# Recurrent mixing block with cross-attention to a context and two MLPs

A Trainium2 kernel in raw Bass, and a series of changes to it. Each change is traced through the code, then its result is given.

The kernel runs a recurrent time-mix over eight batches in two halves, then a channel-mix, multi-head cross-attention over a context, and MLP stages, with the residual `X` kept in SBUF. Every engine carries a counted semaphore: `done` returns a token, `wait` emits a wait only for a count that the engine has not yet waited for, and each `Stream` counts its DMAs in steps of 16. Operands of the accurate matmuls that start in SBUF are split into a high part by the Scalar engine and a low part by GpSimd, and `mm3` adds three products in PSUM. A `Ring` hands out PSUM banks and makes the Tensor engine wait for the token of each bank's last reader. In cross-attention the last stages of a unit are queued in `last_tail` and issued between the matmuls of the next unit.

## The inputs

The reference program's inputs, by name, type and shape:

~~~text
x: float32 [8, 112, 512]
ctx_2048: float32 [8, 375, 512]
mask_BxS2_ik0: int32 [8, 375]
L0_xattn_ln1_w: float32 [512]
L0_xattn_ln1_b: float32 [512]
L0_xattn_ln2_w: float32 [512]
L0_xattn_ln2_b: float32 [512]
L0_xattn_maa_x: float32 [512]
L0_xattn_maa_w1: float32 [512, 160]
L0_xattn_maa_w2: float32 [5, 32, 512]
L0_xattn_maa_stack: float32 [5, 512]
L0_xattn_time_decay: float32 [512]
L0_xattn_decay_w1: float32 [512, 64]
L0_xattn_decay_w2: float32 [64, 512]
L0_xattn_faaaa: float32 [32, 16]
L0_xattn_Wr: float32 [512, 512]
L0_xattn_Wk: float32 [512, 512]
L0_xattn_Wv: float32 [512, 512]
L0_xattn_Wg: float32 [512, 512]
L0_xattn_Wo: float32 [512, 512]
L0_xattn_gn_w: float32 [512]
L0_xattn_gn_b: float32 [512]
L0_xattn_ffn_maa_k: float32 [512]
L0_xattn_ffn_maa_r: float32 [512]
L0_xattn_ffn_Wk: float32 [512, 512]
L0_xattn_ffn_Wr: float32 [512, 512]
L0_xattn_ffn_Wv: float32 [512, 512]
L1_xattn_ln1_scale: float32 [512]
L1_xattn_ln1_offset: float32 [512]
L1_xattn_wq1: float32 [512, 2048]
L1_xattn_bq1: float32 [2048]
L1_xattn_wk1: float32 [512, 2048]
L1_xattn_bk1: float32 [2048]
L1_xattn_wv1: float32 [512, 2048]
L1_xattn_bv1: float32 [2048]
L1_xattn_wo1: float32 [2048, 512]
L1_xattn_bo1: float32 [512]
L1_xattn_bias_k1: float32 [1, 1, 16, 128]
L1_xattn_bias_v1: float32 [1, 1, 16, 128]
L1_xattn_ln2_scale: float32 [512]
L1_xattn_ln2_offset: float32 [512]
L1_xattn_wq2: float32 [512, 2048]
L1_xattn_bq2: float32 [2048]
L1_xattn_wk2: float32 [512, 2048]
L1_xattn_bk2: float32 [2048]
L1_xattn_wv2: float32 [512, 2048]
L1_xattn_bv2: float32 [2048]
L1_xattn_wo2: float32 [2048, 512]
L1_xattn_bo2: float32 [512]
L1_xattn_bias_k2: float32 [1, 1, 16, 128]
L1_xattn_bias_v2: float32 [1, 1, 16, 128]
L1_xattn_ln_mlp_scale: float32 [512]
L1_xattn_ln_mlp_offset: float32 [512]
L1_xattn_w_fc1: float32 [512, 2048]
L1_xattn_b_fc1: float32 [2048]
L1_xattn_w_fc2: float32 [2048, 512]
L1_xattn_b_fc2: float32 [512]
L2_xattn_q_w: float32 [512, 512]
L2_xattn_q_b: float32 [512]
L2_xattn_kv_w: float32 [512, 1024]
L2_xattn_kv_b: float32 [1024]
L2_xattn_out_w: float32 [512, 512]
L2_xattn_out_b: float32 [512]
L2_xattn_postnorm_w: float32 [512]
L2_xattn_mlp_w1: float32 [512, 2048]
L2_xattn_mlp_b1: float32 [2048]
L2_xattn_mlp_w2: float32 [2048, 512]
L2_xattn_mlp_b2: float32 [512]
L3_xattn_w_q: float32 [512, 512]
L3_xattn_w_k: float32 [512, 512]
L3_xattn_w_v: float32 [512, 512]
L3_xattn_w_o: float32 [512, 512]
L3_xattn_alpha: float32 []
~~~

## The kernel

This version passes the check below. Parts that the changes do not touch are left out, as marked.

~~~python
from contextlib import ExitStack
import numpy as np
import concourse.bass as bass
from concourse import mybir
F32 = mybir.dt.float32
F32R = mybir.dt.float32r
I32 = mybir.dt.int32
ACT = mybir.ActivationFunctionType
ALU = mybir.AluOpType
AX = mybir.AxisListType
P = 128
B, T, D = 8, 112, 512
S = 375
SP = S + 1
C = D // P
NT = B * T
HALF = NT // 2
HB = B // 2
H0, S0 = 32, 16
HK, G = 4, 4
KTILES = [(0, 128), (128, 128), (256, SP - 256)]
KTILES2 = KTILES + [(SP, T)]
SK2 = SP + T
H2, D2 = 16, 32
GAP = -1.0e30
# ... lines 26 to 28 left out
VECTORS = [
# ... lines 30 to 41 left out
NVEC = _n
ROWS = ["bo1", "bo2", "b_fc2", "out_b", "mlp_b2"]
UNIQUE = (["k", "r", "v", "g", "o", "fr", "fk", "fv"]
# ... lines 45 to 49 left out
ORDER = ["k", "r", "v", "g", "o"] + UNIQUE
NSLOT = 4
def build(nc, x_in, ctx_in, ctxT_in, prev_in, s0_in, mask_in, w_in, vec_in, rows_in, bv_in,
# ... lines 53 to 55 left out
    def sem(name):
        return stack.enter_context(nc.semaphore(name))
    class Engine:
        def __init__(self, eng, name):
            self.eng, self.sem, self.count, self.seen = eng, sem(name), 0, {}
        def wait(self, *tokens):
            for token in tokens:
                if token is None:
                    continue
                if isinstance(token, list):
                    self.wait(*token)
                    continue
                s, n = token
                if self.seen.get(s.name, 0) < n:
                    self.eng.wait_ge(s, n)
                    self.seen[s.name] = n
        def done(self, instruction):
            self.count += 1
            instruction.then_inc(self.sem, 1)
            return (self.sem, self.count)
        def last(self):
            return (self.sem, self.count) if self.count else None
# ... lines 78 to 82 left out
    class Stream:
        def __init__(self, name):
            self.sem, self.count = sem(name), 0
        def start(self, dst, src, *after):
            sp.wait((self.sem, self.count) if self.count else None, *after)
            sp.eng.dma_start(dst, src).then_inc(self.sem, 16)
            self.count += 16
            return (self.sem, self.count)
    def sb(name, shape, dt=F32):
        return phase[-1].enter_context(nc.sbuf_tensor(name, shape, dt))
    def new_phase(keep=()):
        tokens = [e.last() for e in (pe, act, dve, pool)] + list(keep)
        for e in (pe, act, dve, pool, sp):
            e.wait(*tokens)
        if len(phase) > 1:
            phase.pop().close()
        phase.append(ExitStack())
        stack.enter_context(phase[-1])
# ... lines 101 to 103 left out
    X = sb("residual", [T, B, D])
# ... lines 105 to 112 left out
    Z = sb("normalised", [T, D])
    row = sb("bias_row", [T, D])
    bank = [stack.enter_context(nc.psum_tensor(f"bank{i}", [P, 512], F32)) for i in range(8)]
    def V(name, i, n=P):
        return vec[0:n, VEC_AT[name][0] + i:VEC_AT[name][0] + i + 1]
    class Ring:
        def __init__(self, banks):
            self.banks, self.free, self.at = banks, {b: None for b in banks}, 0
        def take(self):
            i = self.banks[self.at % len(self.banks)]
            self.at += 1
            pe.wait(self.free[i])
            return i
# ... lines 126 to 141 left out
    def stage_next_weight():
        n = w_state["staged"]
        if n < len(ORDER):
            w_state["loaded"] = w_stream.start(Wraw[:], w_in[UNIQUE.index(ORDER[n])], w_state["raw_free"])
            w_state["staged"] += 1
    def feed_weights():
        n = w_state["split"]
        if n == len(ORDER) or n >= NSLOT and (n - NSLOT) not in w_free:
            return
        slot, free = n % NSLOT, w_free.get(n - NSLOT)
        act.wait(w_state["loaded"], free)
        his, los = [], []
        for c in range(0, C, 2):
            his.append(act.done(nc.scalar.copy(Wh[:, slot, c:c + 2, :], Wraw[:, c:c + 2, :])))
        pool.wait(w_state["loaded"], free)
        for i, c in enumerate(range(0, C, 2)):
            pool.wait(his[i])
            los.append(pool.done(nc.gpsimd.tensor_tensor(
                Wl[:, slot, c:c + 2, :], Wraw[:, c:c + 2, :], Wh[:, slot, c:c + 2, :].bitcast(F32),
                ALU.subtract)))
        w_ready[n] = his + los
        w_state["raw_free"] = his + los
        w_state["split"] += 1
        stage_next_weight()
    w_state["use"] = 0
    class Weight:
        def __init__(self, name):
            self.n = w_state["use"]
            assert ORDER[self.n] == name, (ORDER[self.n], name)
            w_state["use"] += 1
            self.slot = self.n % NSLOT
        def need(self):
            while w_state["split"] <= self.n:
                feed_weights()
            pe.wait(w_ready[self.n])
        def block(self, c, a, n):
            return Wh[:, self.slot, c, a:a + n], Wl[:, self.slot, c, a:a + n]
        def give_up(self):
            w_free[self.n] = [pe.last()]
    def mm3(dst, left, right, first, last):
        nc.tensor.matmul(dst, left[0], right[0], start=first, stop=False)
        nc.tensor.matmul(dst, left[0], right[1], start=False, stop=False)
        return nc.tensor.matmul(dst, left[1], right[0], start=False, stop=last)
# ... lines 185 to 197 left out
    def split_sbuf(src, hi, lo, ready, free=()):
        act.wait(ready, *free)
        t_hi = act.done(nc.scalar.copy(hi, src))
        pool.wait(ready, t_hi, *free)
        t_lo = pool.done(nc.gpsimd.tensor_tensor(lo, src, hi.bitcast(F32), ALU.subtract))
        return [t_hi, t_lo]
    def inverse_root(n, src, eps, ready):
        dve.wait(ready)
        t = dve.done(nc.vector.tensor_scalar(rstd[:, 0:n, 1], src, eps, None, ALU.add))
        pool.wait(t)
        return pool.done(nc.gpsimd.tensor_tensor(rstd[:, 0:n, 0], rstd[:, 0:n, 1], minus_half[:, 0:n], ALU.pow))
    def moments(srcs, ready):
# ... lines 210 to 216 left out
    def turn(ring, z, ready):
        i = ring.take()
        pe.wait(ready)
        for c in range(C):
            m = nc.tensor.transpose(bank[i][:, c * T:(c + 1) * T], z[:, c * P:(c + 1) * P], ident[0:T, 0:T])
        return i, pe.done(m)
    z_read = [None]
    def normalised_turn(ring, src, k, t_root):
        dve.wait(t_root, z_read[0])
        t = dve.done(nc.vector.tensor_scalar(Z[:], src, mv[:, k, 0:1], rstd[:, k, 0:1], ALU.subtract, ALU.mult))
        i, z_read[0] = turn(ring, Z[:], t)
        return i, z_read[0], t
    def norm_steps(ring, b, scale, offset, ready, h_free, t_row, out):
        got = {}
        def start():
            t = moments([X[:, b, :]], [ready()])
            dve.wait(t, z_read[0])
            got["z"] = dve.done(nc.vector.tensor_scalar(Z[:], X[:, b, :], mv[:, 0, 0:1], rstd[:, 0, 0:1],
                                                        ALU.subtract, ALU.mult))
            dve.wait(t_row, got["z"])
            got["x"] = dve.done(nc.vector.tensor_tensor(X[:, b, :], X[:, b, :], row[:], ALU.add))
        def finish():
            i, t = turn(ring, Z[:], got["z"])
            z_read[0] = t
            act.wait(t)
            ts = []
            for c in range(C):
                at = bank[i][:, c * T:(c + 1) * T]
                ts.append(act.done(nc.scalar.activation(at, at, ACT.Identity, scale=V(scale, c), bias=V(offset, c))))
            cols = slice(b * T, (b + 1) * T)
            ts = split_psum(bank[i][:, 0:C * T].rearrange("p (c t) -> p c t", c=C), Hh[:, :, cols], Hl[:, :, cols],
                            ts, [h_free])
            ring.free[i] = ts
            out[b] = ts, got["x"]
        return [start, finish]
    row_stream = Stream("row_loaded")
    def load_row(name, *after):
        return row_stream.start(row[:], rows_in[ROWS.index(name)], *after)
# ... lines 255 to 283 left out
    AB = [ab2[:, 0], ab2[:, 1], tmp[:, 0], tmp[:, 1]]
    YB = [yb2[:, 0], yb2[:, 1], x5[:, 0], x5[:, 1]]
    NB = 4
# ... lines 287 to 295 left out
    def flat(ap):
        return ap.rearrange("p b t -> p (b t)")
    def by_batch(ap):
        return ap.rearrange("p (b t) -> p b t", b=HB)
# ... lines 300 to 303 left out
    last_mix = None
    scratch = {"tmp": [None, None], "x5": [None, None], "mx": [None, None]}
    t_prep = {}
    def prepare(half):
        b0 = half * HB
        t_xn, t_sx = [], []
        got = t_prep[half] = {"xn": t_xn, "sx": t_sx}
        def first():
            got["root"] = moments([X[:, b0 + k, :] for k in range(HB)], [constants] * HB)
        def norm(k):
            i, t, _ = normalised_turn(ring, X[:, b0 + k, :], k, got["root"])
            act.wait(t, last_mix)
            ts = [act.done(nc.scalar.activation(xn[:, c, k, 1:T + 1], bank[i][:, c * T:(c + 1) * T], ACT.Identity,
                                                scale=V("ln1_w", c), bias=V("ln1_b", c))) for c in range(C)]
            ring.free[i] = ts
            t_xn.extend(ts)
        def shift():
            act.wait(consts0, last_mix)
            t_xn.append(act.done(nc.scalar.copy(xn[:, :, :, 0], prev[:, 1, :, b0:b0 + HB])))
            pool.wait(t_xn, last_mix)
            for c in range(C):
                t_sx.append(pool.done(nc.gpsimd.tensor_tensor(sx[:, c], xn[:, c, :, 0:T], xn[:, c, :, 1:T + 1],
                                                              ALU.subtract)))
        def low_rank():
            i1, i2 = ring.take(), ring.take()
            pe.wait(consts0)
            for c in range(C):
                dve.wait(t_xn, t_sx[c], scratch["mx"][c % 2])
                t = dve.done(nc.vector.scalar_tensor_tensor(out=mx[:, c % 2], in0=sx[:, c], scalar=V("maa_x", c),
                                                            in1=xn[:, c, :, 1:T + 1], op0=ALU.mult, op1=ALU.add))
                pe.wait(t)
                nc.tensor.matmul(bank[i1][:, 0:HALF], maa_w1[:, c, 0:P], flat(mx[:, c % 2]), start=c == 0, stop=c == C - 1)
                scratch["mx"][c % 2] = pe.done(nc.tensor.matmul(
                    bank[i2][0:32, 0:HALF], maa_w1[:, c, P:160], flat(mx[:, c % 2]), start=c == 0, stop=c == C - 1))
            act.wait(scratch["mx"][1], last_mix)
            got["th"] = [act.done(nc.scalar.activation(th[:], bank[i1][:, 0:HALF], ACT.Tanh)),
                         act.done(nc.scalar.activation(th4[:], bank[i2][0:32, 0:HALF], ACT.Tanh))]
            ring.free[i1] = ring.free[i2] = got["th"]
        return [first, lambda: norm(0), lambda: norm(1), lambda: norm(2), lambda: norm(3), shift, low_rank]
    def mixed(half, j, k):
        got = t_prep[half]
        out_t = []
        pe.wait(got["th"])
        for c in range(C):
            i = ring.take()
            if j < 4:
                left, right = maa_w2[32 * j:32 * j + 32, c * P:(c + 1) * P], th[32 * j:32 * j + 32, :]
            else:
                left, right = maa_w24[:, c * P:(c + 1) * P], th4[:]
            t = pe.done(nc.tensor.matmul(bank[i][:, 0:HALF], left, right, start=True, stop=True))
            s = c % 2
            dve.wait(t, scratch["tmp"][s], got["sx"])
            t = dve.done(nc.vector.scalar_tensor_tensor(
                out=tmp[:, s, :, 0:T], in0=by_batch(bank[i][:, 0:HALF]), scalar=V(f"maa_{j}", c),
                in1=sx[:, c], op0=ALU.add, op1=ALU.mult))
            ring.free[i] = t
            dve.wait(t, scratch["x5"][s], got["xn"])
            t = dve.done(nc.vector.tensor_tensor(x5[:, s], tmp[:, s, :, 0:T], xn[:, c, :, 1:T + 1], ALU.add))
            scratch["tmp"][s] = t
            ts = split_sbuf(flat(x5[:, s]), Xs[k][0][c], Xs[k][1][c], t, [xs_read[k]])
            scratch["x5"][s] = ts
            out_t.append(ts)
        return out_t
    def project_block(weight, o, k, t_in):
        i = ring.take()
        for c in range(C):
            pe.wait(t_in[c])
            m = mm3(bank[i][:, 0:HALF], weight.block(c, o * P, P), (Xs[k][0][c], Xs[k][1][c]), c == 0, c == C - 1)
        xs_read[k] = t = pe.done(m)
        return i, t
    first_steps = prepare(0)
    first_steps[0]()
    feed_weights()
    for f in first_steps[1:]:
        f()
    dve.wait(consts0)
    t_pick_made = [dve.done(nc.vector.tensor_scalar(pick[:, d, :], heads[:], pick_in[:, d:d + 1], None, ALU.mult))
                   for d in range(S0)]
    t_w0 = dve.done(nc.vector.memset(wT[:, :, :, 0:1], 0.0))
    act.wait(consts0)
    ab_free, yb_free = [None] * NB, [None] * NB
    att_read = None
    for half in range(2):
        b0 = half * HB
        t_in1 = mixed(half, 1, 0)
        feed_weights()
        t_in0 = mixed(half, 0, 1)
        i = ring.take()
        for c in range(C):
            pe.wait(t_in1[c])
            nc.tensor.matmul(bank[i][0:64, 0:HALF], dec_w1[:, c, :], Xs[0][0][c].bitcast(F32), start=c == 0, stop=False)
            m = nc.tensor.matmul(bank[i][0:64, 0:HALF], dec_w1[:, c, :], Xs[0][1][c].bitcast(F32), start=False, stop=c == C - 1)
        xs_read[0] = t = pe.done(m)
        act.wait(t)
        ring.free[i] = t_thd = act.done(nc.scalar.activation(thd[:], bank[i][0:64, 0:HALF], ACT.Tanh))
        t_in3 = mixed(half, 3, 0)
        feed_weights()
        pe.wait(t_thd)
        t_w = []
        for c in range(C):
            i = ring.take()
# ... lines 405 to 409 left out
            act.wait(t)
            t_w.append(act.done(nc.scalar.activation(inner, inner, ACT.Exp, scale=-1.0)))
        t_k, t_r, t_v = [], [], []
        wk = Weight("k")
        wk.need()
        for o in range(C):
            i, t = project_block(wk, o, 1, t_in0)
            act.wait(t)
            ring.free[i] = t = act.done(nc.scalar.copy(flat(kT[:, o]), bank[i][:, 0:HALF]))
            t_k.append(t)
        wk.give_up()
# ... lines 421 to 424 left out
        for o in range(C):
            i, t = project_block(wr, o, 0, t_in3)
            act.wait(t)
            ring.free[i] = t = act.done(nc.scalar.copy(flat(rT[:, o]), bank[i][:, 0:HALF]))
            t_r.append(t)
        wr.give_up()
# ... lines 431 to 443 left out
        for o in range(C):
            s = o % 2
            dve.wait(t_k[o], t_r[o], t_v[o], scratch["tmp"][s], scratch["x5"][s], att_read)
            t = dve.done(nc.vector.scalar_tensor_tensor(out=tmp[:, s, :, 0:T], in0=rT[:, o], scalar=V("u", o), in1=kT[:, o],
                                                        op0=ALU.mult, op1=ALU.mult))
# ... lines 449 to 454 left out
            dve.wait(t1, t2)
            t_att.append(dve.done(nc.vector.tensor_tensor(flat(att[:, o]), flat(att[:, o]), flat(x5[:, s]), ALU.add)))
            scratch["x5"][s] = t_att[-1]
        ab_free[2:4], yb_free[2:4] = scratch["tmp"], scratch["x5"]
        wg = Weight("g")
        sums = []
        t_c, t_g = {}, {}
        t_kv_of, t_y_of = {}, {}
        steps = [(o, d) for o in range(C) for d in range(S0)]
        picked = {}
        var_read = [None, None]
        def spread(n):
            if n < len(steps):
                o, d = steps[n]
                i = pick_ring.take()
                pe.wait(t_v[o], t_pick_made)
                nc.tensor.matmul(bank[i][:, 0:HALF], pick[:, d, :], vh[o], start=True, stop=False)
                picked[n] = i, pe.done(nc.tensor.matmul(bank[i][:, 0:HALF], pick[:, d, :], vl[o], start=False, stop=True))
        def sum_rows(n, t):
            o, d = steps[n]
            j = y_banks[o % 2]
            pe.wait(t)
            if d == 0:
                pe.wait(ring.free.get(j))
            yb_free[n % NB] = t = pe.done(nc.tensor.matmul(
                bank[j][:, 0:HALF], place[:, S0 - 1 - d:S0 - 1 - d + P], flat(YB[n % NB]),
                start=d == 0, stop=d == S0 - 1))
            if d == S0 - 1:
                dve.wait(t, t_att[o])
                ring.free[j] = t_att[o] = dve.done(nc.vector.tensor_tensor(
                    flat(att[:, o]), bank[j][:, 0:HALF], flat(att[:, o]), ALU.add))
        def gate(o):
            wg.need()
            i, t = project_block(wg, o, 1, t_in4)
            act.wait(t, t_kv_of[o])
            ring.free[i] = t_g[o] = act.done(nc.scalar.activation(flat(kT[:, o]), bank[i][:, 0:HALF], ACT.Silu))
        def centre(o):
            i = ring.take()
            pe.wait(t_att[o])
            t = pe.done(nc.tensor.matmul(bank[i][:, 0:HALF], heads[:], flat(att[:, o]), start=True, stop=True))
            dve.wait(t)
            ring.free[i] = t_c[o] = dve.done(nc.vector.scalar_tensor_tensor(
                out=flat(att[:, o]), in0=bank[i][:, 0:HALF], scalar=-1.0 / S0, in1=flat(att[:, o]),
                op0=ALU.mult, op1=ALU.add))
        def variance(o):
            s = o % 2
            pool.wait(t_c[o], scratch["mx"][s])
            t = pool.done(nc.gpsimd.tensor_tensor(flat(mx[:, s]), flat(att[:, o]), flat(att[:, o]), ALU.mult))
            i = ring.take()
            pe.wait(t)
            scratch["mx"][s] = t = pe.done(nc.tensor.matmul(bank[i][:, 0:HALF], heads[:], flat(mx[:, s]), start=True, stop=True))
            dve.wait(t, t_y_of[o])
            ring.free[i] = t_c[o] = dve.done(nc.vector.tensor_scalar(flat(rT[:, o]), bank[i][:, 0:HALF], 1.0 / S0, 1e-5,
                                                                     ALU.mult, ALU.add))
        prep = prepare(1) if half == 0 else []
        ahead, lag = 3, 2
        pick_ring = Ring([0, 1, 2, 3])
        pick_ring.free = ring.free
        ring.banks = [4, 5]
        t_init = {}
        def initial(n):
            if n < len(steps):
                o, d = steps[n]
                act.wait(ab_free[n % NB])
                t_init[n] = act.done(nc.scalar.copy(AB[n % NB][:, :, 0], s0[:, o, d, b0:b0 + HB]))
        for n in range(ahead):
            spread(n)
            if n < 2:
                initial(n)
        for n, (o, d) in enumerate(steps):
            s = n % NB
            spread(n + ahead)
            i, t = picked.pop(n)
            initial(n + 2)
            dve.wait(t, ab_free[s], t_k[o])
            ring.free[i] = t_kv_of[o] = t = dve.done(nc.vector.tensor_tensor(
                AB[s][:, :, 1:T + 1], by_batch(bank[i][:, 0:HALF]), kT[:, o], ALU.mult))
            dve.wait(t, t_init.pop(n), t_w[o])
            t = dve.done(nc.vector.tensor_tensor_scan(flat(AB[s]), flat(wT[:, o]), flat(AB[s]), 0.0, ALU.mult, ALU.add))
            pool.wait(t, yb_free[s], t_r[o])
            ab_free[s] = t_y_of[o] = t = pool.done(nc.gpsimd.tensor_tensor(YB[s], AB[s][:, :, 0:T], rT[:, o], ALU.mult))
            sums.append((n, t))
            if len(sums) > lag:
                sum_rows(*sums.pop(0))
            if o > 0 and d == 4:
                gate(o - 1)
            if o > 0 and d == 7:
                centre(o - 1)
            if o > 0 and d == 10:
                variance(o - 1)
            if prep and d in (2, 12):
                prep.pop(0)()
            if n in (20, 40):
                feed_weights()
# ... lines 549 to 554 left out
        variance(C - 1)
        scratch["tmp"], scratch["x5"] = ab_free[2:4], yb_free[2:4]
        t_gn = []
        for f in prep:
# ... lines 559 to 563 left out
        for o in range(C):
# ... lines 565 to 567 left out
            t = dve.done(nc.vector.scalar_tensor_tensor(out=flat(att[:, o]), in0=flat(att[:, o]), scalar=V("gn_w", o),
                                                        in1=flat(rT[:, o]), op0=ALU.mult, op1=ALU.mult))
            dve.wait(t, t_g[o])
            t = dve.done(nc.vector.scalar_tensor_tensor(out=flat(att[:, o]), in0=flat(att[:, o]), scalar=V("gn_b", o),
                                                        in1=flat(kT[:, o]), op0=ALU.add, op1=ALU.mult))
            t_gn.append(split_sbuf(flat(att[:, o]), Xs[0][0][o], Xs[0][1][o], t, [pe.last()]))
        att_read = t_gn
        wo = Weight("o")
        wo.need()
        for i4 in range(HB):
# ... lines 578 to 583 left out
            dve.wait(t)
            ring.free[i] = dve.done(nc.vector.tensor_tensor(X[:, b0 + i4, :], bank[i][0:T, :], X[:, b0 + i4, :], ALU.add))
        wo.give_up()
        feed_weights()
# ... lines 588 to 605 left out
    def ffn_norm(half):
# ... lines 607 to 617 left out
        t_xn[half] = ts
        pool.wait(ts)
        for c in range(C):
            h = slice(half * HB, half * HB + HB)
# ... lines 622 to 691 left out
    for b in range(B):
# ... lines 693 to 698 left out
        dve.wait(t, t_rr[b], ft[b % 2])
        ring.free[i] = t = dve.done(nc.vector.tensor_tensor(f_tmp[:, b % 2, :], bank[i][0:T, :], rr[:, b, :], ALU.mult))
        pool.wait(t)
        t_x[b] = ft[b % 2] = pool.done(nc.gpsimd.tensor_tensor(X[:, b, :], f_tmp[:, b % 2, :], X[:, b, :], ALU.add))
        if b >= 1:
            lag_steps += norm_steps(ring, b - 1, "a1_s", "a1_o", lambda b=b: t_x[b - 1], h_read, t_row, normed)
        for _ in range(1 if b == 1 else 2):
            if lag_steps:
                lag_steps.pop(0)()
        if b % 3 == 0:
            feed_weights()
    wv.give_up()
    lag_steps.pop(0)()
    new_phase()
    ctx_raw = sb("ctx_raw", [P, C, SP])
# ... lines 714 to 722 left out
    PT = sb("probs_T", [P, HK, 3, T])
    oh = sb("o_hi", [P, HK, T], F32R)
    ol = sb("o_lo", [P, HK, T], F32R)
    bv = sb("v_bias", [P, 2, D])
    mxs = sb("max", [T, HK])
    nb = sb("minus_max", [T, HK])
    ssum = sb("sum", [T, HK])
    rsum = sb("inv_sum", [T, HK])
# ... lines 731 to 735 left out
    def load_ctx(n):
        if n < len(units):
            ctx_loaded[0] = ctx_stream.start(ctx_raw[:], ctxT_in[units[n][2]], ctx_raw_free[0])
    load_ctx(0)
    cx_free, cx_ready = [None, None], [None, None]
    def split_ctx(n):
        if n < len(units):
            s = n % 2
            ts = []
            for c in range(0, C, 2):
                ts += split_sbuf(ctx_raw[:, c:c + 2, :], cxh[:, s, c:c + 2, :], cxl[:, s, c:c + 2, :],
                                 ctx_loaded[0], [cx_free[s]])
            cx_ready[s] = ctx_raw_free[0] = ts
            load_ctx(n + 1)
    split_ctx(0)
    work = Ring([0, 1, 2, 3])
    last_tail = [], norm_steps(work, B - 1, "a1_s", "a1_o", lambda: t_x[B - 1], h_read, t_row, normed)
    t_logit_free = [None] * HK
    free = {"K": None, "V": None, "P": None, "PT": None, "o": None, "q": None, "bv": None, "qg": None}
    def tail(u):
        t_p, t_vs, wo_block, b = u["t_p"], u["t_v"], u["wo"], u["b"]
        t_pt = []
        def transposes(h):
            i = work.take()
            pe.wait(t_p[h])
            for j, (k0, kn) in enumerate(KTILES):
                m = nc.tensor.transpose(bank[i][0:kn, j * T:(j + 1) * T], Pm[:, h, k0:k0 + kn], ident[0:T, 0:T])
            t = pe.done(m)
            e, f = (act, nc.scalar.copy) if h % 2 else (dve, nc.vector.tensor_copy)
            e.wait(t, free["PT"])
            work.free[i] = t2 = e.done(f(PT[:, h].rearrange("p j t -> p (j t)"), bank[i][:, 0:3 * T]))
            t_pt.append(t2)
            if h == HK - 1:
                free["P"] = t
        def values():
            i = work.take()
            pe.wait(t_pt, t_vs)
            for h in range(HK):
                for j, (k0, kn) in enumerate(KTILES):
                    m = nc.tensor.matmul(bank[i][:, h * T:(h + 1) * T], Vt[0:kn, j, h * P:(h + 1) * P],
                                         PT[0:kn, h, j, :], start=j == 0, stop=j == 2)
            t = pe.done(m)
            free["V"] = free["PT"] = t
            ts = split_psum(bank[i][:, 0:HK * T], oh[:].rearrange("p h t -> p (h t)"),
                            ol[:].rearrange("p h t -> p (h t)"), t, [free["o"]])
            work.free[i] = ts
            u["t_o"] = ts
        def outputs():
            i = work.take()
            wo_block.need()
            pe.wait(u["t_o"])
            for h in range(HK):
                m = mm3(bank[i][0:T, :], (oh[:, h, :], ol[:, h, :]), wo_block.block(h, 0, D), h == 0, h == HK - 1)
            free["o"] = t = pe.done(m)
            dve.wait(t, t_x[b])
            work.free[i] = t_x[b] = dve.done(nc.vector.tensor_tensor(X[:, b, :], bank[i][0:T, :], X[:, b, :], ALU.add))
            if b == B - 1:
                wo_block.give_up()
        parts = [[], [lambda: transposes(0)], [lambda: transposes(1)], [lambda: transposes(2), lambda: transposes(3)]]
        rest = [values, outputs]
        if u["norm"] and b > 0:
            start, finish = norm_steps(work, b - 1, *u["norm"], lambda: t_x[b - 1], h_read[(b - 1) // HB], u["t_row"], normed)
            parts[0].append(start)
            parts[2].append(finish)
        if u["norm"] and b == B - 1:
            rest += norm_steps(work, b, *u["norm"], lambda: t_x[b], h_read[b // HB], u["t_row"], normed)
        return parts, rest
    def run_part(u):
        for f in u[0].pop(0) if u[0] else []:
            f()
    def run_rest(u):
        if u[1]:
            u[1].pop(0)()
    n_unit = 0
    h_read = [None, None]
    for layer in (1, 2):
        for g in range(G):
            wq = Weight(f"q{layer}_{g}")
            wk = Weight(f"k{layer}_{g}")
            wv = Weight(f"v{layer}_{g}")
            wo = Weight(f"o{layer}_{g}")
            t_bv = bv_stream.start(bv[:], bv_in[(layer - 1) * G + g], free["bv"])
            wq.need()
            t_q = [[], []]
            def queries(half, h):
                cols = slice(half * HALF, (half + 1) * HALF)
                i = work.take()
                pe.wait([normed[b][0] for b in range(half * HB, half * HB + HB)])
                for c in range(C):
                    m = mm3(bank[i][:, 0:HALF], wq.block(c, h * P, P), (Hh[:, c, cols], Hl[:, c, cols]),
                            c == 0, c == C - 1)
                h_read[half] = t = pe.done(m)
                act.wait(t, free["qg"])
                work.free[i] = t = act.done(nc.scalar.activation(qg[:, h, cols], bank[i][:, 0:HALF], ACT.Identity,
                                                                 bias=V(f"bq{layer}", g * HK + h)))
                t_q[half].append(t)
            for h in range(HK):
                queries(0, h)
                for _ in range((0, 3, 1, 0)[h]):
                    run_part(last_tail)
                if h == 3:
                    run_rest(last_tail)
            feed_weights()
            bk0 = VEC_AT[f"bias_k{layer}"][0] + g * HK
            learned = vec[:, bk0:bk0 + HK]
            t_lk = split_sbuf(learned, Kh[:, :, S], Kl[:, :, S], None, [free["K"]])
            for b in range(B):
                s = n_unit % 2
                cxr = cx_ready[s]
                u = {"b": b, "wo": wo, "t_v": [], "t_p": [], "t_row": t_row,
                     "norm": None if g < G - 1 else ("a2_s", "a2_o") if layer == 1 else ("am_s", "am_o")}
                t_qs = split_sbuf(qg[:, :, b * T:(b + 1) * T], qh[:], ql[:], t_q[b // HB], [free["q"]])
                if b == B - 1:
                    free["qg"] = t_qs
                wk.need()
                pe.wait(cxr)
                t_ks = []
                for h in range(HK):
                    i = work.take()
                    for c in range(C):
                        m = mm3(bank[i][:, 0:SP], wk.block(c, h * P, P), (cxh[:, s, c, :], cxl[:, s, c, :]),
                                c == 0, c == C - 1)
                    t = pe.done(m)
                    ts = split_psum(bank[i][:, 0:S], Kh[:, h, 0:S], Kl[:, h, 0:S], t, [free["K"]],
                                    bias=V(f"bk{layer}", g * HK + h))
                    work.free[i] = ts
                    t_ks.append(ts)
                    run_part(last_tail)
                    if b == 0 and h:
                        run_rest(last_tail)
                    if h == 0:
                        split_ctx(n_unit + 1)
                if b == B - 1:
                    wk.give_up()
                if b < HB:
                    queries(1, b)
                if b == HB - 1:
                    wq.give_up()
                wv.need()
                for j, (k0, kn) in enumerate(KTILES):
                    i = work.take()
                    for c in range(C):
                        m = mm3(bank[i][0:kn, :], (cxh[:, s, c, k0:k0 + kn], cxl[:, s, c, k0:k0 + kn]),
                                wv.block(c, 0, D), c == 0, c == C - 1)
                    t = pe.done(m)
                    if j == 0:
                        run_rest(last_tail)
                    dve.wait(t, t_bv, free["V"])
                    work.free[i] = t = dve.done(nc.vector.tensor_tensor(Vt[0:kn, j, :], bank[i][0:kn, :],
                                                                        bv[0:kn, j // 2, :], ALU.add))
                    u["t_v"].append(t)
                    if j >= 1:
                        run_rest(last_tail)
                cx_free[s] = pe.last()
                free["bv"] = dve.last()
                if b == B - 1:
                    wv.give_up()
                pe.wait(t_qs, t_lk)
                t_m = []
                for h in range(HK):
                    pe.wait(t_ks[h], t_logit_free[h])
                    t = pe.done(mm3(bank[4 + h][0:T, 0:SP], (qh[:, h, :], ql[:, h, :]), (Kh[:, h, :], Kl[:, h, :]),
                                    True, True))
                    dve.wait(t)
                    t_m.append(dve.done(nc.vector.tensor_reduce(mxs[:, h:h + 1], bank[4 + h][0:T, 0:SP], AX.X, ALU.max)))
                free["K"] = free["q"] = pe.last()
                n_unit += 1
                for h in range(HK):
                    dve.wait(t_m[h])
                    t = dve.done(nc.vector.tensor_scalar(nb[:, h:h + 1], mxs[:, h:h + 1], -SCALE1, None, ALU.mult))
                    act.wait(t, free["P"])
                    t_logit_free[h] = t = act.done(nc.scalar.activation(
                        Pm[:, h, :], bank[4 + h][0:T, 0:SP], ACT.Exp, bias=nb[:, h:h + 1], scale=SCALE1,
                        accum_out=ssum[:, h:h + 1]))
                for h in range(HK):
                    dve.wait(t_logit_free[h])
                    t = dve.done(nc.vector.reciprocal(rsum[:, h:h + 1], ssum[:, h:h + 1]))
                    pool.wait(t)
                    u["t_p"].append(pool.done(nc.gpsimd.tensor_scalar(Pm[:, h, :], Pm[:, h, :], rsum[:, h:h + 1], 1.0,
                                                                      ALU.mult, ALU.mult)))
                last_tail = tail(u)
                if g == 0 and b == 0:
                    t_x = [normed[k][1] for k in range(B)]
                    t_row = load_row("bo2" if layer == 1 else "b_fc2", t_x)
                feed_weights()
    for _ in range(4):
        run_part(last_tail)
    while last_tail[1]:
        run_rest(last_tail)
    def mlp(tag, bias, func, t_h, t_x):
        Gf = sb(f"g_{tag}", [P, 2, HALF])
        Gh = sb(f"g_hi_{tag}", [P, C, NT], F32R)
        Gl = sb(f"g_lo_{tag}", [P, C, NT], F32R)
        gf_free = [None, None]
        gh_free = [None, None]
        n = 0
        for g in range(4):
            w1 = Weight(f"m{tag}a_{g}")
            w2 = Weight(f"m{tag}b_{g}")
            w1.need()
            t_g = {}
            for half in range(2):
                cols = slice(half * HALF, (half + 1) * HALF)
                pe.wait(t_h[half * HB:half * HB + HB])
                for o in range(C):
                    i = ring.take()
                    for c in range(C):
                        m = mm3(bank[i][:, 0:HALF], w1.block(c, o * P, P), (Hh[:, c, cols], Hl[:, c, cols]),
                                c == 0, c == C - 1)
                    t = pe.done(m)
                    s = n % 2
                    n += 1
                    act.wait(t, gf_free[s])
                    ring.free[i] = t = act.done(nc.scalar.activation(Gf[:, s], bank[i][:, 0:HALF], func,
                                                                     bias=V(bias, g * C + o)))
                    t_g[half, o] = gf_free[s] = split_sbuf(Gf[:, s], Gh[:, o, cols], Gl[:, o, cols], t, [gh_free[half]])
                if half == 0:
                    feed_weights()
            w1.give_up()
            w2.need()
            for b in range(B):
                i = ring.take()
                for o in range(C):
                    pe.wait(t_g[b // HB, o])
                    m = mm3(bank[i][0:T, :], (Gh[:, o, b * T:(b + 1) * T], Gl[:, o, b * T:(b + 1) * T]),
                            w2.block(o, 0, D), o == 0, o == C - 1)
                t = pe.done(m)
                gh_free[b // HB] = t
                dve.wait(t, t_x[b])
                ring.free[i] = t_x[b] = dve.done(nc.vector.tensor_tensor(X[:, b, :], bank[i][0:T, :], X[:, b, :], ALU.add))
                if b == HB:
                    feed_weights()
            w2.give_up()
        return t_x
    new_phase()
    ring = Ring(list(range(8)))
    t_h = [normed[b][0] for b in range(B)]
    mlp("1", "b_fc1", ACT.Gelu, t_h, [normed[b][1] for b in range(B)])
    new_phase()
    ring = Ring([0, 1, 2, 3])
# ... lines 976 to 984 left out
    NPT = 3
    PT = sb("probs2_T", [P, NPT, 4, T])
# ... lines 987 to 989 left out
    A = sb("attended", [T, D])
# ... lines 991 to 1045 left out
    def split_context(b):
        nonlocal t_cx, t_ctx
        t_cx = []
        for c in range(0, C, 2):
            t_cx += split_sbuf(ctx_raw[:, c:c + 2], cxh[:, c:c + 2], cxl[:, c:c + 2], t_ctx, [cx_free])
        if b + 1 < B:
            t_ctx = ctx2_stream.start(ctx_raw[:], ctxT_in[b + 1], t_cx)
# ... lines 1053 to 1060 left out
    def latent_keys(b):
        nonlocal t_klat, t_klat_split
        if b % HB == 0:
            t_klat = project2(wk, b // HB, "k2_b", lambda o: Kl_f[:, o, :], t_klat_split)
        k = b % HB
        t_klat_split = split_sbuf(Kl_f[:, :, k * T:(k + 1) * T], Kh[:, :, SP:SK2], Kl[:, :, SP:SK2], t_klat, key_read)
    def values(b, j):
        nonlocal cx_free
        k0, kn = KTILES2[j]
# ... lines 1070 to 1079 left out
    def queries(b):
        nonlocal t_qs, t_mask, t_mask_in
        t_qs = split_sbuf(q2[:, :, b * T:(b + 1) * T], qh[:], ql[:], t_q, key_read)
        dve.wait(t_mask_in, logits_read)
        t_mask = dve.done(nc.vector.tensor_scalar(mask[:, 0:SP], mask_i[:], 0.0, GAP, ALU.is_equal, ALU.mult))
        if b + 1 < B:
            t_mask_in = mask_stream.start(mask_i[:], mask_in[b + 1], t_mask)
    t_e = [None] * 4
    def logits(b, o):
# ... lines 1089 to 1100 left out
        key_read[o] = pe.last()
        dve.wait(t_m)
        t = dve.done(nc.vector.tensor_scalar(nb[:, 4 * o:4 * o + 4], mxs[:, 4 * o:4 * o + 4], -SCALE2, None, ALU.mult))
        act.wait(t)
# ... lines 1105 to 1109 left out
    def block(b, o):
        nonlocal n_head
        later = []
        def transposes(k):
            nonlocal n_head
            s = n_head % NPT
            n_head += 1
            i = ring.take()
            pe.wait(t_e[k])
            for j, (k0, kn) in enumerate(KTILES2):
                m = nc.tensor.transpose(bank[i][0:kn, j * T:(j + 1) * T], Pm[:, k, k0:k0 + kn], ident[0:T, 0:T])
            prob_read[k] = t = pe.done(m)
            act.wait(t, pt_read[s])
            ring.free[i] = t = act.done(nc.scalar.copy(PT[:, s].rearrange("p j t -> p (j t)"), bank[i][:, 0:4 * T]))
            later.append((k, s, t))
        def product():
            k, s, t = later.pop(0)
            h = 4 * o + k
            pe.wait(t, [t_vs[b % 2, j] for j in range(4)])
            for j, (k0, kn) in enumerate(KTILES2):
                m = nc.tensor.matmul(bank[o_bank[b]][0:T, h * D2:(h + 1) * D2], PT[0:kn, s, j, :],
                                     Vt[0:kn, b % 2, j, h * D2:(h + 1) * D2], start=j == 0, stop=j == 3)
            pt_read[s] = value_read[b % 2] = pe.done(m)
        if o == 0:
            o_bank[b] = ring.take()
            ring.banks = [i for i in ring.banks if i != o_bank[b]]
        transposes(0)
        transposes(1)
        for k in range(2, 4):
            transposes(k)
            product()
        product()
        product()
# ... lines 1143 to 1259 left out
    t_row = load_row("mlp_b2")
    dve.wait(t_row)
    t_x = [dve.done(nc.vector.tensor_tensor(X[:, b, :], X[:, b, :], row[:], ALU.add)) for b in range(B)]
    mlp("2", "mlp_b1", ACT.Gelu_apprx_tanh, t_h2, t_x)
# ... lines 1264 to 1272 left out
    PT = sb("probs3_T", [P, 2, 3, T])
    A = sb("attended3", [T, 2, D])
# ... lines 1275 to 1278 left out
    O = [Z, row]
# ... lines 1280 to 1283 left out
    def load_rows(b, after):
        s = b % 2
        sp.wait((rows3[s], n_rows3[s]) if n_rows3[s] else None, after)
        sp.eng.dma_start(ctx_n[:, s, 0:2, :], ctx_in[b, 0:2 * P].rearrange("(j p) d -> p j d", p=P)).then_inc(rows3[s], 16)
        sp.eng.dma_start(ctx_n[0:S - 2 * P, s, 2, :], ctx_in[b, 2 * P:S]).then_inc(rows3[s], 16)
        n_rows3[s] += 32
        return (rows3[s], n_rows3[s])
# ... lines 1291 to 1375 left out
    def gathered_turn(b):
        s, cols = b % 2, slice(b * T, (b + 1) * T)
        i, a_read[s] = turn(ring, A[:, s, :], t_a[b])
        ring.free[i] = t_pc[b] = split_psum(bank[i][:, 0:C * T].rearrange("p (c t) -> p c t", c=C), Hh[:, :, cols],
                                            Hl[:, :, cols], a_read[s], [h_free])
# ... lines 1381 to 1398 left out
    for b in range(B):
# ... lines 1400 to 1405 left out
        s = b % 2
        dve.wait(t, (out_sems[s], stored[s]) if stored[s] else None)
        ring.free[i] = t = dve.done(nc.vector.scalar_tensor_tensor(
            out=O[s][:], in0=bank[i][0:T, :], scalar=V("alpha", 0, T), in1=X[:, b, :], op0=ALU.mult, op1=ALU.add))
# ... lines 1410 to 1417 left out
def _chunked(w):
    return np.ascontiguousarray(w.reshape(C, P, w.shape[1]).transpose(1, 0, 2))
def kernel(**inputs):
# ... lines 1421 to 1483 left out
    for name, a in arrays.items():
        a = np.ascontiguousarray(a)
        feeds[f"in_{name}"] = a
        args.append(nc.dram_tensor(f"in_{name}", a.shape, mybir.dt.from_np(a.dtype), kind="ExternalInput").ap())
    args.append(nc.dram_tensor("out_y", (B, T, D), F32, kind="ExternalOutput").ap())
# ... lines 1489 to 1492 left out
~~~

## The check

Each version is built for the chip and then run in the instruction-level simulator with its race detector on. The run must end, and the outputs must be finite and agree with the reference within bounds. A version can fail by a data race (a PSUM bank conflict among them), a semaphore race, a deadlock, NaN or inf, wrong values, a read of memory that it has not written, or a refusal by the build. The simulator fills memory that was never written with NaN and refuses most reads of bytes that still belong to an earlier tile.

## Change 1, to the kernel above

~~~diff
--- before.py
+++ after.py
@@ -891,7 +891,7 @@
                 if b == B - 1:
                     wv.give_up()
                 pe.wait(t_qs, t_lk)
-                t_m = []
+                t_e, t_m = [], []
                 for h in range(HK):
                     pe.wait(t_ks[h], t_logit_free[h])
                     t = pe.done(mm3(bank[4 + h][0:T, 0:SP], (qh[:, h, :], ql[:, h, :]), (Kh[:, h, :], Kl[:, h, :]),
@@ -900,10 +900,11 @@
                     t_m.append(dve.done(nc.vector.tensor_reduce(mxs[:, h:h + 1], bank[4 + h][0:T, 0:SP], AX.X, ALU.max)))
                 free["K"] = free["q"] = pe.last()
                 n_unit += 1
+                split_ctx(n_unit)
+                dve.wait(t_m)
+                t = dve.done(nc.vector.tensor_scalar(nb[:], mxs[:], -SCALE1, None, ALU.mult))
+                act.wait(t, free["P"])
                 for h in range(HK):
-                    dve.wait(t_m[h])
-                    t = dve.done(nc.vector.tensor_scalar(nb[:, h:h + 1], mxs[:, h:h + 1], -SCALE1, None, ALU.mult))
-                    act.wait(t, free["P"])
                     t_logit_free[h] = t = act.done(nc.scalar.activation(
                         Pm[:, h, :], bank[4 + h][0:T, 0:SP], ACT.Exp, bias=nb[:, h:h + 1], scale=SCALE1,
                         accum_out=ssum[:, h:h + 1]))
~~~

The change computes all four columns of `nb` in one instruction and adds a call `split_ctx(n_unit)` after the logits. Two things are to be checked: whether the waits order the single write of `nb` after every `mxs` column and after the earlier exponentials, and whether `ctx_raw` holds the context of unit `n_unit` when the added call splits it.

`dve.wait(t_m)` names all four reductions, so the one write of `nb` follows every column of `mxs`, and `act.wait(t, free["P"])` puts the exponentials after it. The earlier unit's exponentials read `nb`; DVE waited for each `t_logit_free[h]` before that unit's reciprocals. This place holds.

In unit u the call at `h` 0 is `split_ctx(u + 1)`, which fills slot (u + 1) % 2 and then reloads `ctx_raw` with context u + 2. The added call splits u + 1 again, so that slot receives context u + 2. While such a load lies between, ACT waits for it, and its start waited for the first split.

The loops make 2 × 4 × 8 = 64 units. In unit 62 the first call splits context 63, and `load_ctx(64)` starts nothing. The second call's ACT copy waits only for the load of 63 and `cx_free[1]`, a PE token of unit 61. Neither follows GpSimd's subtraction reading `cxh[:, 1, 0:2, :]`, which ACT rewrites: a race. The bytes rewritten there are equal, so this rewrite alone changes no value; the wrong contexts before it do, but outputs are compared only after the run.

Verdict: it fails with a data race.

Result: the version failed with a data race.

~~~text
RaceCondition: Single-core race (core 0)
WRITE(ctx_hi) without proper synchronization with prior op READ(ctx_hi) which is Pool instruction #924, but this WRITE is only synchronized with Pool instructions through #923.
Prior Instruction I-23561 :  PL TensorTensor wait:S[act_done]>=1603 out=[dt.float32r@ctx_lo_set+1504:[[3008, 128], [1, 752]]] in=[dt.float32@ctx_raw_set:[[1504, 128], [1, 752]], dt.float32@ctx_hi_set+1504:[[3008, 128], [1, 752]]] op=AluOpType.subtract  update:S[pool_done]++1
Current Instruction I-23773 : ACT TensorCopy out=[dt.float32r@ctx_hi_set+1504:[[3008, 128], [1, 752]]] in=[dt.float32@ctx_raw_set:[[1504, 128], [1, 752]]]  update:S[act_done]++1
~~~

## Change 2, to the kernel above

~~~diff
--- before.py
+++ after.py
@@ -357,8 +357,8 @@
                 out=tmp[:, s, :, 0:T], in0=by_batch(bank[i][:, 0:HALF]), scalar=V(f"maa_{j}", c),
                 in1=sx[:, c], op0=ALU.add, op1=ALU.mult))
             ring.free[i] = t
-            dve.wait(t, scratch["x5"][s], got["xn"])
-            t = dve.done(nc.vector.tensor_tensor(x5[:, s], tmp[:, s, :, 0:T], xn[:, c, :, 1:T + 1], ALU.add))
+            pool.wait(t, scratch["x5"][s], got["xn"])
+            t = pool.done(nc.gpsimd.tensor_tensor(x5[:, s], tmp[:, s, :, 0:T], xn[:, c, :, 1:T + 1], ALU.add))
             scratch["tmp"][s] = t
             ts = split_sbuf(flat(x5[:, s]), Xs[k][0][c], Xs[k][1][c], t, [xs_read[k]])
             scratch["x5"][s] = ts
@@ -380,7 +380,7 @@
     t_pick_made = [dve.done(nc.vector.tensor_scalar(pick[:, d, :], heads[:], pick_in[:, d:d + 1], None, ALU.mult))
                    for d in range(S0)]
     t_w0 = dve.done(nc.vector.memset(wT[:, :, :, 0:1], 0.0))
-    act.wait(consts0)
+    pool.wait(consts0)
     ab_free, yb_free = [None] * NB, [None] * NB
     att_read = None
     for half in range(2):
~~~

The change moves the addition that forms `x5` in `mixed` from the Vector engine to GpSimd, and moves a wait on `consts0` from the Scalar engine to GpSimd. Two things are to be checked: whether `last_mix` covers the GpSimd reads of `xn` before `prepare(1)` rewrites it, and whether the Scalar engine is ordered after `consts0` before it copies `s0`.

In `mixed` the addition now reads `xn` on GpSimd, and `prepare(1)` rewrites `xn` from the Scalar engine. The addition's token `t` enters `split_sbuf` as `ready`, where `act.wait(ready, *free)` precedes the high copy. The steps of `prepare(1)` are popped in the `steps` loop, whose printed lines never call `mixed`. By then the Scalar engine has itself waited for each addition of half 0, so the rewrite is ordered whatever `last_mix` names.

The other buffers follow too. `scratch["tmp"][s]` now holds the GpSimd token, for which DVE waits before rewriting `tmp`; `pool.wait` takes both tokens of the earlier split before `x5` is rewritten, and the DVE token before `tmp` is read.

The function `shift` of `prepare(0)` contains `act.wait(consts0, last_mix)`, and all of `first_steps` runs before the removed line. `Engine.wait` skips a count already in `seen`, so the removed line emitted no wait. The copies of `s0` in `initial` come later on the Scalar engine and stay behind `consts0`. The added GpSimd wait names loads that complete anyway.

Verdict: it passes the check.

Result: the version passed the check.

## Change 3, to the kernel above

~~~diff
--- before.py
+++ after.py
@@ -511,25 +511,18 @@
         pick_ring = Ring([0, 1, 2, 3])
         pick_ring.free = ring.free
         ring.banks = [4, 5]
-        t_init = {}
-        def initial(n):
-            if n < len(steps):
-                o, d = steps[n]
-                act.wait(ab_free[n % NB])
-                t_init[n] = act.done(nc.scalar.copy(AB[n % NB][:, :, 0], s0[:, o, d, b0:b0 + HB]))
         for n in range(ahead):
             spread(n)
-            if n < 2:
-                initial(n)
         for n, (o, d) in enumerate(steps):
             s = n % NB
             spread(n + ahead)
             i, t = picked.pop(n)
-            initial(n + 2)
+            pool.wait(ab_free[s])
+            t_init = pool.done(nc.gpsimd.tensor_copy(AB[s][:, :, 0], s0[:, o, d, b0:b0 + HB]))
             dve.wait(t, ab_free[s], t_k[o])
             ring.free[i] = t_kv_of[o] = t = dve.done(nc.vector.tensor_tensor(
                 AB[s][:, :, 1:T + 1], by_batch(bank[i][:, 0:HALF]), kT[:, o], ALU.mult))
-            dve.wait(t, t_init.pop(n), t_w[o])
+            dve.wait(t, t_init, t_w[o])
             t = dve.done(nc.vector.tensor_tensor_scan(flat(AB[s]), flat(wT[:, o]), flat(AB[s]), 0.0, ALU.mult, ALU.add))
             pool.wait(t, yb_free[s], t_r[o])
             ab_free[s] = t_y_of[o] = t = pool.done(nc.gpsimd.tensor_tensor(YB[s], AB[s][:, :, 0:T], rT[:, o], ALU.mult))
~~~

The change replaces the Scalar engine's copies of `s0` into `AB`, issued two steps ahead, with a GpSimd copy issued in each step. Two things are to be checked: whether GpSimd is ordered after the load of `s0` before its first copy, and whether each write of column 0 of `AB[s]` falls after the slot's earlier accesses and before its scan.

The Scalar engine's wait for `consts0`, in `shift` of `prepare(0)` and named again before the loop over halves, stood ahead of its copies of `s0` and remains. After it, every `mixed` call runs `split_sbuf`, where the Scalar engine makes a high copy and GpSimd waits for its token `t_hi`. Those calls precede step 0, so GpSimd reaches its first copy of `s0` only after `consts0` is complete.

Slot `s` returns every `NB` = 4 steps. Its last access in a step is the GpSimd multiply, which waits for the scan and leaves its token in `ab_free[s]`. `pool.wait(ab_free[s])` precedes the new copy, so the copy follows that multiply and its scan without resting on the order of the Pool queue: the Trainium skill's "GPSIMD Engine Reference" says consecutive Pool instructions are no barrier between cores. For slots 2 and 3 the first tokens come from `scratch["tmp"]`, the same ones DVE waits for.

DVE's product writes columns `1:T + 1`, the copy column 0, so they do not overlap. The scan waits for both through `dve.wait(t, t_init, t_w[o])`. The copy stands ahead of its own step's multiply on GpSimd, so the waits form no circle.

Verdict: it passes the check.

Result: the version passed the check.
